# A change to a kernel

A Trainium2 kernel in raw Bass. Each change is traced through the code before it is run; then its result is given, and at the end why.

## The inputs

The reference program's inputs, by name, type and shape:

~~~text
x: float32 [8, 128, 128]
ctx_768: float32 [8, 77, 96]
g_xattn: float32 [2]
g_ffn: float32 [2]
L0_xattn_Wq: float32 [128, 1024]
L0_xattn_Wk: float32 [96, 1024]
L0_xattn_Wv: float32 [96, 1024]
L0_xattn_Wout: float32 [1024, 128]
L0_xattn_bout: float32 [128]
L0_ffn_Wr: float32 [128, 8]
L0_ffn_W1: float32 [8, 128, 512]
L0_ffn_W3: float32 [8, 128, 512]
L0_ffn_W2: float32 [8, 512, 128]
L1_xattn_Wq: float32 [128, 1024]
L1_xattn_Wk: float32 [96, 1024]
L1_xattn_Wv: float32 [96, 1024]
L1_xattn_Wo: float32 [1024, 128]
L1_xattn_bo: float32 [128]
L1_ffn_w_router: float32 [128, 8]
L1_ffn_w_gating: float32 [128, 8]
L1_ffn_w_gate: float32 [8, 128, 512]
L1_ffn_w_up: float32 [8, 128, 512]
L1_ffn_w_down: float32 [8, 512, 128]
~~~

## The kernel

This version passes the check below. Parts that the changes do not touch are left out, as marked.

~~~python
from contextlib import ExitStack
import numpy as np
import concourse.bass as bass
from concourse import mybir
F32 = mybir.dt.float32
F32R = mybir.dt.float32r
BF16 = mybir.dt.bfloat16
U32 = mybir.dt.uint32
ALU = mybir.AluOpType
ACT = mybir.ActivationFunctionType
AX = mybir.AxisListType
P = 128
D = 128
C = 96
B, S, M = 8, 128, 77
T = B * S
TT = T // P
KEYS = B * M
KT = -(-KEYS // P)
KLAST = KEYS - (KT - 1) * P
H0, DH0 = 8, 128
H1, DH1 = 16, 64
E, F = 8, 512
FT = F // P
TOPK = 2
CAP = max(1, -(-T * TOPK * 5 // (4 * E)))
SLOTS = E * CAP
EPS = 1e-5
BANK = 512
SCALE0 = 1.5 * DH0 ** -0.5
SCALE1 = DH1 ** -0.5
def f32(ap):
    return ap.bitcast(F32)
class Split:
    def __init__(self, hi, lo):
        self.hi, self.lo = hi, lo
    def __getitem__(self, at):
        return Split(self.hi[at], self.lo[at])
    def view(self, pattern, **sizes):
        return Split(self.hi.rearrange(pattern, **sizes), self.lo.rearrange(pattern, **sizes))
def matmul3(pe, out, lhsT, rhs, start=True, stop=True):
    pe.matmul(out, lhsT.hi, rhs.hi, start=start, stop=False)
    pe.matmul(out, lhsT.hi, rhs.lo, start=False, stop=False)
    return pe.matmul(out, lhsT.lo, rhs.hi, start=False, stop=stop)
class Core:
# ... lines 46 to 49 left out
    def sb(self, name, shape, dt=F32):
        return self.stack.enter_context(self.nc.sbuf_tensor("sb_" + name, shape, dt))
# ... lines 52 to 59 left out
def keep_busy(pe, g, bank, n):
    for _ in range(n):
        pe.matmul(g.psum[:, bank, :], g.warm[:, 0:P], g.warm[:], start=True, stop=True)
# ... lines 63 to 91 left out
def layernorm_apply(dve, x, moments, rstd, xn, done):
    for t in range(TT):
        dve.tensor_scalar(xn[:, t, :], x[:, t, :], moments[:, t, 0:1], rstd[:, t:t + 1],
                          ALU.subtract, ALU.mult).then_inc(done, 1)
def prepare0(core, g, io):
    nc = core.nc
    with ExitStack() as stack:
# ... lines 99 to 118 left out
        pe_done, hi_done, lo_done = c.sem("a_pe"), c.sem("a_hi"), c.sem("a_lo")
# ... lines 120 to 124 left out
        JOBS = V0 + KT
        WARM = {WQ: 14, QK: 8, KEY[0]: 4}
        def slot(j):
            return g.psum[:, 2 * (j % 4):2 * (j % 4) + 2, :].rearrange("p b n -> p (b n)")
        def evacuation(j):
# ... lines 130 to 142 left out
            if j < V0:
                half = ps.rearrange("p (b n) -> p b n", b=2)[:, :, 0:KEYS // 2]
                return half, g.keys0[:, KEY.index(j), :].view("p (b n) -> p b n", b=2), 1.0
# ... lines 146 to 165 left out
        def _(act):
# ... lines 167 to 171 left out
            for j in range(JOBS):
                if j == KEY[0]:
                    act.wait_ge(loaded["wout"], 16)
                    act.copy(wout_s.hi, wout[:]).then_inc(wout_hi, 1)
                ps, to, factor = evacuation(j)
                act.wait_ge(pe_done, j + 1)
                act.activation(to.hi, ps, ACT.Copy, scale=factor).then_inc(hi_done, 1)
            act.wait_ge(loaded["small"], 64)
            act.activation(g.gates[:], gates_raw[:], ACT.Tanh).then_inc(hi_done, 1)
        @block.gpsimd
        def _(pool):
# ... lines 183 to 192 left out
            for t in range(TT):
                pool.tensor_scalar(xn[:, t, :], g.x[:, t, :], moments[:, t, 0:1], rstd[:, t:t + 1],
                                   ALU.subtract, ALU.mult).then_inc(xn_done, 1)
        @block.vector
        def _(dve):
            step = Chain(dve, g.dve_steps)
            dve.memset(warm[:], 0.0).then_inc(warm_done, 1)
            for j in range(JOBS):
# ... lines 201 to 204 left out
                if j == KEY[0]:
                    dve.wait_ge(wout_hi, 1)
                    dve.tensor_tensor(wout_s.lo, wout[:], f32(wout_s.hi), ALU.subtract).then_inc(wout_lo, 1)
                ps, to, factor = evacuation(j)
                dve.wait_ge(hi_done, j + 1)
                if factor == 1.0:
                    dve.tensor_tensor(to.lo, ps, f32(to.hi), ALU.subtract).then_inc(lo_done, 1)
                else:
                    dve.scalar_tensor_tensor(out=to.lo, in0=ps, scalar=factor, in1=f32(to.hi),
                                             op0=ALU.mult, op1=ALU.subtract).then_inc(lo_done, 1)
        @block.tensor
        def _(pe):
            pe.wait_ge(warm_done, 1)
            for j in range(JOBS):
                ps = slot(j)
                wait(pe, lo_done, j - 3)
# ... lines 221 to 236 left out
                elif j == QK:
                    pe.wait_ge(lo_done, WK + 1)
                    for h in range(H0):
                        last = matmul3(pe, ps[0:C, h * D:(h + 1) * D], wkT[:, h, :], wqT[:, h, :])
                elif j == VO:
                    pe.wait_ge(lo_done, WV + 1)
# ... lines 243 to 249 left out
                elif j < V0:
                    pe.wait_ge(lo_done, QK + 1)
# ... lines 252 to 256 left out
                else:
                    pe.wait_ge(lo_done, VO + 1)
# ... lines 259 to 284 left out
def route_normalise(eng, g, t):
    r = g.route
    eng.wait_ge(r.rstd_done, t // PAIR + 1)
    eng.tensor_scalar(r.xn[:, t, :], g.x[:, t, :], g.moments[:, t, 0:1], r.rstd[:, t:t + 1],
                      ALU.subtract, ALU.mult).then_inc(r.xn_done, 1)
def route_turn(pe, g, p):
    r = g.route
    pe.wait_ge(r.xn_done, PAIR * (p + 1))
    for i in range(PAIR):
        last = pe.transpose(r.turned_ps[:, i * P:(i + 1) * P], r.xn[:, p * PAIR + i, :], g.ident[:])
    last.then_inc(r.turned, 1)
def route_copy(act, g, p):
    r = g.route
    act.wait_ge(r.turned, p + 1)
    act.copy(r.xnT[:], r.turned_ps).then_inc(r.turned_out, 1)
# ... lines 300 to 394 left out
def alloc_routing(core, g):
# ... lines 396 to 402 left out
    r.earlier, r.ones = core.sb("earlier", [P, P], BF16), core.sb("ones_bf", [P, P], BF16)
# ... lines 404 to 410 left out
        core.sb(n, [P, TOPK, TT]) for n in ("pos", "over", "slot_base", "where_to"))
    r.scatter_at = core.sb("scatter_at", [P, TOPK, TT], U32)
    (r.wr_loaded, r.const_done, r.biased, r.x_done, r.var_done, r.rstd_done, r.xn_done, r.turned, r.turned_out,
     r.logits_done, r.clipped, r.best_done, r.expert_done, r.chosen_done, r.read_done, r.counted_done, r.seen_done, r.pos_done, r.placed, r.at_done, r.scattered) = (
        core.sem("r_" + n) for n in (
            "wr", "const", "biased", "x", "var", "rstd", "xn", "turned", "turnedout", "logits", "clipped", "best", "expert",
# ... lines 417 to 419 left out
    bank = g.psum[:, 7, :]
    r.back_ps, r.turned_ps = bank[:, 0:PAIR * D], bank[:, PAIR * D:PAIR * D + PAIR * P]
    r.logits_ps = bank[:, 0:PAIR * E].rearrange("p (t e) -> p t e", e=E)
    def pos_ps(p):
        at = g.psum[:, 0, :] if p == TT // PAIR - 2 else bank
        return at[:, PAIR * E:2 * PAIR * E].rearrange("p (t e) -> p t e", e=E)
    r.pos_ps = pos_ps
def attention0(core, g, io):
    nc = core.nc
    with ExitStack() as stack:
# ... lines 430 to 438 left out
        turned, hi_done, lo_done = c.sem("b_turned"), c.sem("b_hi"), c.sem("b_lo")
        pv_done, out_done, back_done = (c.sem("b_" + n) for n in ("pv", "out", "back"))
# ... lines 441 to 444 left out
        half = KEYS // 2
        def scores(u):
            return g.psum[:, 2 * (u % 2):2 * (u % 2) + 2, 0:half]
        def turned_bank(i):
            return g.psum[:, 4 + i, :]
        out_ps = g.psum[:, 6, 0:2 * P]
# ... lines 451 to 464 left out
        def _(sp):
            sp.dma_start(r.wr[:], io["L0_ffn_Wr"]).then_inc(r.wr_loaded, 16)
            sp.dma_start(g.wo1[:], io["L1_xattn_Wo"].rearrange("(t p) d -> p t d", p=P)).then_inc(g.wo1_loaded, 16)
            for j, name in enumerate(("L1_xattn_Wq", "L1_xattn_Wk", "L1_xattn_Wv")):
# ... lines 469 to 532 left out
        def _(pe):
# ... lines 534 to 541 left out
            def step(turn, s):
                if exists(turn, s):
                    q = g.xnT[:, (turn * 2 + s % 2) * P:(turn * 2 + s % 2 + 1) * P]
                    wait(pe, exp_done, unit(turn, s - 1))
                    for b in range(2):
                        last = matmul3(pe, scores(s)[:, b, :], q,
                                       g.keys0[:, s // 2, b * half:(b + 1) * half])
                    last.then_inc(scores_done, 1)
                if exists(turn, s - 2):
# ... lines 551 to 554 left out
                    for i, (a, b) in enumerate(CHUNKS):
                        wait(pe, lo_done, unit(turn, u - 1) * 2 + i + 1)
# ... lines 557 to 559 left out
                        last.then_inc(turned, 1)
# ... lines 561 to 566 left out
                if s % 2 == 0 and exists(turn, s - 4):
                    pe.wait_ge(lo_done, unit(turn, s - 3) * 2 + 1)
# ... lines 569 to 571 left out
                if s % 2 == 1 and exists(turn, s - 5):
                    pe.wait_ge(lo_done, unit(turn, s - 4) * 2 + 2)
# ... lines 574 to 589 left out
            keep_busy(pe, g, 2, 10)
        @block.scalar
        def _(act):
            def step(turn, s):
                if s == 4 and exists(turn, s - 5):
                    act.wait_ge(pv_done, turn * H0)
                    act.copy(outT[:], out_ps).then_inc(out_done, 1)
                if exists(turn, s - 2):
# ... lines 598 to 600 left out
                    for i, (a, b) in enumerate(CHUNKS):
                        act.wait_ge(turned, unit(turn, u) * 2 + i + 1)
                        act.copy(weightsT[(u // 2) % 2].hi[:, a:b, u % 2, :],
                                 turned_bank(i)[:, 0:(b - a) * P].rearrange("p (k q) -> p k q", q=P)).then_inc(hi_done, 1)
                if exists(turn, s):
                    act.wait_ge(max_done, unit(turn, s + 1))
                    wait(act, turned, unit(turn, s - 3) * 2)
# ... lines 608 to 615 left out
        def _(dve):
            own = Own(dve, g.dve_steps)
            def step(turn, s):
# ... lines 619 to 623 left out
                if exists(turn, s - 2):
                    u = s - 2
                    for i, (a, b) in enumerate(CHUNKS):
                        dve.wait_ge(hi_done, unit(turn, u) * 2 + i + 1)
                        dve.tensor_tensor(weightsT[(u // 2) % 2].lo[:, a:b, u % 2, :],
                                          turned_bank(i)[:, 0:(b - a) * P].rearrange("p (k q) -> p k q", q=P),
                                          f32(weightsT[(u // 2) % 2].hi[:, a:b, u % 2, :]),
                                          ALU.subtract).then_inc(lo_done, 1)
# ... lines 632 to 681 left out
def load_expert(sp, io, names, e, raw, loaded, which=(0, 1, 2)):
# ... lines 683 to 702 left out
VALUE_JOBS = 2 * KT
EARLY_VALUES = 4
# ... lines 705 to 714 left out
def value_product(pe, g, n, ps):
    kt, odd = n // 2, n % 2
    for i in range(2):
        first = odd * (H1 // 2) + 4 * i
# ... lines 719 to 721 left out
def value_copy(act, g, n, ps):
    if n >= VALUE_RING:
        act.wait_ge(g.values_stored[n % VALUE_RING], values_stored_by(n - VALUE_RING))
    return act.copy(g.staged_values[n % VALUE_RING][0:value_rows(n)].rearrange("p h d -> p (h d)"),
                    ps[0:value_rows(n)].rearrange("p b n -> p (b n)"))
def store_values(sp, g, n):
    for b, k, rows, at in value_segments(n):
        sp.dma_start(g.values1[b].rearrange("(h o k) d -> o k h d", o=2, k=M)[n % 2, k:k + rows],
                     g.staged_values[n % VALUE_RING][at:at + rows]).then_inc(g.values_stored[n % VALUE_RING], 16)
def wait_values(sp, g, b):
    end = ((b + 1) * M - 1) // P * 2 + 2
    for n in range(max(0, end - VALUE_RING), end):
        sp.wait_ge(g.values_stored[n % VALUE_RING], values_stored_by(n))
def dispatch(core, g, io):
    nc = core.nc
    with ExitStack() as stack:
        c = core.scope(stack)
        wo = g.wo1
        wqT, wkT = c.split("wq1T", [P, H1 // 2, D]), c.split("wk1T", [P, H1 // 2, C])
        wvT, wo_s = c.split("wv1T", [P, H1 // 2, C]), c.split("wo1s", [P, H1 // 2, D])
# ... lines 742 to 746 left out
        pe_done, hi_done, lo_done = c.sem("c_pe"), c.sem("c_hi"), c.sem("c_lo")
        WV, WQ, WK, VO, VO_B, QK, QK_B = range(7)
        VALUES = 7
        JOBS = VALUES + EARLY_VALUES
        RAW = {WQ: (0, D), WK: (1, C), WV: (2, C)}
        RING = 3
        def slot(j):
            return g.psum[:, 2 * (j % RING):2 * (j % RING) + 2, :]
# ... lines 755 to 770 left out
        def _(sp):
# ... lines 772 to 778 left out
            for n in range(2):
                sp.wait_ge(hi_done, VALUES + n + 1)
                store_values(sp, g, n)
# ... lines 782 to 790 left out
        def _(act):
            def evacuate(j):
                act.wait_ge(pe_done, j + 1)
                if is_value(j):
                    value_copy(act, g, j - VALUES, slot(j)).then_inc(hi_done, 1)
                    return
                ps, to, factor = evacuation(j)
                act.activation(to.hi, ps, ACT.Copy, scale=factor).then_inc(hi_done, 1)
            act.wait_ge(g.wo1_loaded, 16)
            act.copy(wo_s.hi, wo[:]).then_inc(wo_hi, 1)
# ... lines 801 to 807 left out
            for j in range(VALUES, JOBS):
                evacuate(j)
        @block.vector
        def _(dve):
            step, own = Chain(dve, g.dve_steps), Own(dve, g.dve_steps)
            def evacuate(j):
                ps, to, factor = evacuation(j)
                dve.wait_ge(hi_done, j + 1)
                if factor == 1.0:
                    dve.tensor_tensor(to.lo, ps, f32(to.hi), ALU.subtract).then_inc(lo_done, 1)
                else:
                    for o in range(2):
                        last = dve.scalar_tensor_tensor(out=to.lo[:, o], in0=ps[:, o], scalar=factor,
                                                        in1=f32(to.hi[:, o]), op0=ALU.mult, op1=ALU.subtract)
                    last.then_inc(lo_done, 1)
# ... lines 823 to 829 left out
            dve.tensor_tensor(wo_s.lo, wo[:], f32(wo_s.hi), ALU.subtract).then_inc(wo_lo, 1)
# ... lines 831 to 842 left out
            dve.tensor_tensor(lead[:], r.top[:, :, 1], r.top[:, :, 0], ALU.subtract).then_inc(lead_done, 1)
# ... lines 844 to 856 left out
        def _(pe):
            def free(j):
                if is_value(j - RING):
                    pe.wait_ge(hi_done, j - RING + 1)
                elif j >= RING:
                    pe.wait_ge(lo_done, j - RING + 1)
            def turn_weights(j):
# ... lines 864 to 867 left out
                for i in range(H1 // 2):
# ... lines 869 to 872 left out
            def fold(j, lhs, rhs, part):
                free(j)
                for i in range(H1 // 4):
                    for odd in range(2):
                        at, pair = slice(odd * DH1, (odd + 1) * DH1), part * (H1 // 4) + i
# ... lines 878 to 882 left out
            keep_busy(pe, g, SPARE, 6)
            route_turn(pe, g, last_pair)
            keep_busy(pe, g, SPARE, 2)
            route_logits(pe, g, last_pair)
            turn_weights(WK)
            pe.wait_ge(lo_done, WV + 1)
            pe.wait_ge(wo_lo, 1)
            fold(VO, wvT, wo_s, 0)
            keep_busy(pe, g, SPARE, 1)
            route_count(pe, g, last_pair)
            keep_busy(pe, g, SPARE, 4)
            fold(VO_B, wvT, wo_s, 1)
            keep_busy(pe, g, SPARE, 6)
            pe.wait_ge(lo_done, WK + 1)
            fold(QK, wkT, wqT, 0)
            fold(QK_B, wkT, wqT, 1)
            pe.wait_ge(lo_done, VO_B + 1)
            for j in range(VALUES, JOBS):
                free(j)
                value_product(pe, g, j - VALUES, slot(j)).then_inc(pe_done, 1)
def experts0(core, g, io):
    nc = core.nc
    with ExitStack() as stack:
# ... lines 906 to 911 left out
        hid = [c.split(f"ehid{i}", [P, FT, CAP]) for i in range(2)]
# ... lines 913 to 918 left out
        turned, turned_hi, turned_lo = c.sem("d_turned"), c.sem("d_turnedhi"), c.sem("d_turnedlo")
# ... lines 920 to 931 left out
        def up_bank(f, which):
            return g.psum[:, 2 * (f % 2) + which, 0:CAP]
        def down_ps(i):
            return g.psum[:, 5 + i % 2, 0:CAP]
        turned_ps = g.psum[:, 4, 0:CAP]
        back_ps = g.psum[:, 7, 0:NT * D].rearrange("p (s d) -> p s d", d=D)
# ... lines 938 to 941 left out
        def _(sp):
            def load(e):
# ... lines 944 to 946 left out
                sp.wait_ge(turned, e - 1)
# ... lines 948 to 950 left out
            for e in range(2, E):
                if e < EARLY_VALUES:
                    store_values(sp, g, e)
                load(e)
        @block.gpsimd
        def _(pool):
            def low(i, n):
                i = i % 2
                return pool.tensor_tensor(parts[i][n].lo, raw[i][n][:], f32(parts[i][n].hi), ALU.subtract)
            def up_low(turn, i, n):
                e = turn * 2 + i
                wait(pool, up_done, (e - 1) * FT)
# ... lines 963 to 976 left out
        def _(act):
            def split_weight(turn, i, n):
# ... lines 979 to 981 left out
                if n == 0:
                    wait(act, up_done, (e - 1) * FT)
                if n == 2:
                    wait(act, down_done, e - 1)
                act.copy(parts[i % 2][n].hi, raw[i % 2][n][:]).then_inc(down_w_hi if n == 2 else up_w_hi, 1)
            def tokens_hi(turn, i):
                act.wait_ge(turned, turn * 2 + i + 1)
                act.copy(tokensT[i % 2].hi, turned_ps).then_inc(turned_hi, 1)
            def hidden_high(turn, i, f):
# ... lines 991 to 995 left out
                act.wait_ge(mult_done, e * FT + f + 1)
                act.copy(hid[i % 2].hi[:, f, :], hidden[f % 2][:]).then_inc(hid_hi, 1)
# ... lines 998 to 1002 left out
            def step(turn, i, ahead=True):
                e = turn * 2 + i
                for f in range(FT):
                    n = e * FT + f
                    if f == 0:
                        hidden_high(turn, i - 1, FT - 1)
# ... lines 1009 to 1013 left out
                    if f == 0:
                        split_weight(turn, i, 2)
                    else:
                        hidden_high(turn, i, f - 1)
                    if f == 1 and ahead:
                        split_weight(turn, i + 1, 1)
                    if f == 1 and ahead:
                        tokens_hi(turn, i + 1)
                    if f == 3:
                        store(turn, i - 2)
            for n in range(2):
                split_weight(0, 0, n)
            tokens_hi(0, 0)
            turns(step, act)
            hidden_high(E // 2, -1, FT - 1)
            for i in range(2):
                store(E // 2, i - 2)
        @block.vector
        def _(dve):
            def tokens_lo(turn, i):
                dve.wait_ge(turned_hi, turn * 2 + i + 1)
                dve.tensor_tensor(tokensT[i % 2].lo, turned_ps, f32(tokensT[i % 2].hi),
                                  ALU.subtract).then_inc(turned_lo, 1)
            def copy_down(turn, i):
                if before(turn, i):
                    return
                dve.wait_ge(down_done, turn * 2 + i + 1)
                dve.tensor_copy(down_out[:], down_ps(i)).then_inc(down_copied, 1)
            def copy_result(turn, i):
                if before(turn, i):
                    return
                e = turn * 2 + i
                dve.wait_ge(back_done, e + 1)
                wait(dve, stored[i % 2], CREDIT + (turn + (i // 2)) * 32)
                dve.tensor_copy(result[i % 2][0:FIRST, 0, :], back_ps[0:FIRST, 0, :])
                dve.tensor_copy(result[i % 2][0:LIKE, 1:NT, :], back_ps[0:LIKE, 1:NT, :]).then_inc(result_done, 1)
            def hidden_low(turn, i, f):
                if before(turn, i):
                    return
                dve.wait_ge(hid_hi, (turn * 2 + i) * FT + f + 1)
                dve.tensor_tensor(hid[i % 2].lo[:, f, :], hidden[f % 2][:], f32(hid[i % 2].hi[:, f, :]),
                                  ALU.subtract).then_inc(hid_lo, 1)
            def step(turn, i, ahead=True):
                e = turn * 2 + i
                for f in range(FT):
                    n = e * FT + f
                    if f == 0:
                        copy_down(turn, i - 2)
                        hidden_low(turn, i - 1, FT - 1)
                    if f == 2:
                        copy_result(turn, i - 2)
                    dve.wait_ge(silu_done, n + 1)
                    wait(dve, hid_lo, n - 1)
                    dve.tensor_tensor(hidden[f % 2][:], silu[f % 2][:], up_bank(f, 1), ALU.mult).then_inc(mult_done, 1)
                    if f == 2 and ahead:
                        tokens_lo(turn, i + 1)
                    if f > 0:
                        hidden_low(turn, i, f - 1)
            for i in range(2):
                dve.sem_inc(stored[i], CREDIT)
            dve.sem_inc(down_copied, 1)
            dve.wait_ge(w_loaded[0], 32)
            dve.wait_ge(up_w_hi, 2)
# ... lines 1077 to 1086 stand in the diff
                e = turn * 2 + i
                pe.wait_ge(r_loaded[i % 2], (turn + i // 2) * 32 + 32)
                wait(pe, turned_lo, e)
                wait(pe, up_done, (e - 1) * FT)
                for s, (a, b) in enumerate(TILES):
                    last = pe.transpose(turned_ps[:, a:b], rows[i % 2][0:b - a, s, :], g.ident[0:b - a, 0:b - a])
                last.then_inc(turned, 1)
            def down(turn, i, f):
                if before(turn, i):
                    return
                e = turn * 2 + i
                if f == 0:
                    pe.wait_ge(down_w_lo, e + 1)
                    wait(pe, down_copied, e)
                pe.wait_ge(hid_lo, e * FT + f + 1)
                last = matmul3(pe, down_ps(i), parts[i % 2][2][:, f * D:(f + 1) * D], hid[i % 2][:, f, :],
                               start=f == 0, stop=f == FT - 1)
                if f == FT - 1:
                    last.then_inc(down_done, 1)
            def back(turn, i):
                if before(turn, i):
                    return
                e = turn * 2 + i
                pe.wait_ge(down_copied, e + 2)
                wait(pe, result_done, e + 1)
                for s, (a, b) in enumerate(TILES):
                    last = pe.transpose(back_ps[0:b - a, s, :], down_out[:, a:b], g.ident[:])
                last.then_inc(back_done, 1)
            def step(turn, i, ahead=True):
                e = turn * 2 + i
                pe.wait_ge(up_w_lo, e * 2 + 2)
                pe.wait_ge(turned_lo, e + 1)
                for f in range(FT):
                    n = e * FT + f
                    wait(pe, mult_done, n - 1)
                    for which in range(2):
                        last = matmul3(pe, up_bank(f, which), parts[i][which][:, f * P:(f + 1) * P], tokensT[i])
                    last.then_inc(up_done, 1)
                    down(turn, i - 1, f)
                    if f == 0 and ahead:
                        transposes(turn, i + 1)
                    if f == 1:
                        back(turn, i - 2)
            pe.sem_inc(result_done, 1)
            transposes(0, 0)
# ... lines 1132 to 1140 stand in the diff
        c = core.scope(stack)
        gathered = c.sb("gathered", [P, TT, TOPK, D])
        xn = g.route.xn
        stats, moments = g.stats, g.moments
        var_eps, rstd = c.sb("ln_var2", [P, TT]), c.sb("ln_rstd2", [P, TT])
        gated_bias = c.sb("gated_bias", [P, D])
        HT = TT // 2
        got = [c.sem(f"v_gathered{t}") for t in range(TT)]
# ... lines 1149 to 1155 stand in the diff
        half_keys = KEYS // 2
        def key_slot(h):
            return g.psum[:, 2 * (h % RING):2 * (h % RING) + 2, :]
        value_slot = g.psum[:, 6:8, :]
        def keys(h):
# ... lines 1161 to 1167 stand in the diff
        @block.gpsimd
        def _(pool):
            def power(d):
                at = slice(d * HT, (d + 1) * HT)
                pool.wait_ge(var_done, d + 1)
                pool.tensor_tensor(rstd[:, at], var_eps[:, at], g.minus_half[:, at], ALU.pow).then_inc(rstd_done, 1)
            for i in range(2):
                pool.memset(g.raw_values[i][:, NT1 - 1, :], 0.0).then_inc(pad_done, 1)
            for i in range(2):
                pool.wait_ge(g.experts_stored[i], CREDIT + 32 * (E // 2))
            for t in range(TT):
                for k in range(TOPK):
                    pool.indirect_dma_start(
# ... lines 1181 to 1189 stand in the diff
                pool.tensor_tensor(g.x[:, t, :], g.x[:, t, :], gated_bias[:], ALU.add)
# ... lines 1191 to 1215 stand in the diff
            def keys_low(first, last):
                for h in range(first, last):
                    ps, to = keys(h)
                    dve.wait_ge(hi_done, KEY[h] + 1)
                    dve.tensor_tensor(to.lo, ps, f32(to.hi), ALU.subtract).then_inc(lo_done, 1)
            def variance(d):
                at = slice(d * HT, (d + 1) * HT)
                dve.tensor_scalar(var_eps[:, at], moments[:, at, 1], EPS, None, ALU.add).then_inc(var_done, 1)
            def normalise(d):
                dve.wait_ge(rstd_done, d + 1)
# ... lines 1226 to 1233 stand in the diff
                for k in range(TOPK):
                    step(dve.scalar_tensor_tensor(out=g.x[:, t, :], in0=gathered[:, t, k, :],
                                                  scalar=g.token_weights[:, k, t:t + 1], in1=g.x[:, t, :],
                                                  op0=ALU.mult, op1=ALU.add))
                step(dve.bn_stats(stats[:, t, :], g.x[:, t, :]))
                last = dve.bn_aggr(moments[:, t, :], stats[:, t, :])
# ... lines 1240 to 1251 stand in the diff
                for t in range(d * HT, (d + 1) * HT):
                    pe.wait_ge(xn_done, t + 1)
# ... lines 1254 to 1259 stand in the diff
                        pe.wait_ge(hi_done, VALUE[n - 1] + 1)
                    last = value_product(pe, g, EARLY_VALUES + n, value_slot)
                else:
                    h = KEY.index(j)
                    wait(pe, lo_done, h - RING + 1)
                    for b in range(2):
# ... lines 1266 to 1277 stand in the diff
def load_values(sp, g, b, i):
    rows = g.values1.rearrange("b n d -> (b n) d")[bass.ds(b * N1, N1), :]
    sp.dma_start(g.raw_values[i][:, 0:NT1 - 1, :],
                 rows[0:(NT1 - 1) * P, :].rearrange("(t p) d -> p t d", p=P)).then_inc(g.values_loaded[i], 16)
    sp.dma_start(g.raw_values[i][0:LAST1, NT1 - 1, :], rows[(NT1 - 1) * P:N1, :]).then_inc(g.values_loaded[i], 16)
def attention1(core, g, io):
    nc = core.nc
    with ExitStack() as stack:
        c = core.scope(stack)
        NT, LAST = NT1, LAST1
        CHUNKS = [(0, 4), (4, 8), (8, NT)]
        xnT, raw_values, values_loaded = g.xn1T, g.raw_values, g.values_loaded
        pad_done = c.sem("e_pad")
        one = NT * 2 * D
        values = [g.folds[:, i * one:(i + 1) * one].rearrange("p (t w d) -> p t w d", w=2, d=D) for i in range(2)]
        PAIRED = 12
        neg_max = c.sb("neg_max1", [P, H1])
        den, rden = c.sb("den1", [P, H1]), c.sb("rden1", [P, H1])
        weights = [c.sb(f"weights1_{i}", [P, NT * P]) for i in range(2)]
        by_head = [w[:, 0:N1].rearrange("p (h k) -> p h k", k=M) for w in weights]
        weightsT = Split(*(g.folds[:, 2 * one + i * NT * P:2 * one + (i + 1) * NT * P] for i in range(2)))
        v_hi, v_lo = c.sem("e_vhi"), c.sem("e_vlo")
        scores_done, max_done, sub_done, exp_done = (c.sem("e_" + n) for n in ("scores", "max", "sub", "exp"))
        biased_done = c.sem("e_biased")
        den_done, rden_done, norm_done = c.sem("e_den"), c.sem("e_rden"), c.sem("e_norm")
        turned, hi_done, lo_done = c.sem("e_turned"), c.sem("e_hi"), c.sem("e_lo")
        pv_done, x_part, x_done = c.sem("e_pv"), c.sem("e_xpart"), c.sem("e_x")
        HALF = PAIRED // 2
        GROUPS = [(0, 0, HALF), (1, HALF, PAIRED), (2, PAIRED, H1)]
        NC = len(CHUNKS)
        paired_ps = g.psum[:, 0:2, 0:HALF * M].rearrange("p b (h k) -> p b h k", k=M)
        other_ps = g.psum[:, 2, 0:(H1 - PAIRED) * M].rearrange("p (h k) -> p h k", k=M)
        def paired(by):
            return by[:, 0:PAIRED].rearrange("p (b h) -> p b h", b=2)
        def shifted(i):
            return by_head[i][:, 0:PAIRED, :].rearrange("p (b h) k -> p b h k", b=2)
        def chunk(p):
            a, z = CHUNKS[p]
            return g.psum[:, 3 + p, 0:(z - a) * P]
        def output(i):
            return g.psum[:, 6 + i, 0:2 * D]
        def value_high(i):
            return values[i][:, :, 0, :]
        def value_low(i):
            return values[i][:, :, 1, :]
        def turns(step, engine):
            for turn in range(B // 2 + 1):
                for i in range(2):
                    step(turn, i, turn < B // 2, turn > 0)
        def middle(turn, i, new):
            return (new or i == 0) and turn + i > 0
        def buffer_before(i):
            return (i - 1) % 2
        block = stack.enter_context(nc.Block())
        @block.sync
        def _(sp):
            def step(turn, i, new, old):
                if new and old:
                    b = turn * 2 + i
# ... lines 1337 to 1342 stand in the diff
        @block.gpsimd
        def _(pool):
            for i in range(2):
                pool.memset(weights[i][:, N1:NT * P], 0.0).then_inc(pad_done, 1)
            def step(turn, i, new, old):
                if not middle(turn, i, new):
                    return
                b = turn * 2 + i - 1
                j = buffer_before(i)
                pool.wait_ge(rden_done, b + 1)
                pool.tensor_tensor(by_head[j], by_head[j], rden[:].unsqueeze(2).to_broadcast([P, H1, M]),
                                   ALU.mult).then_inc(norm_done, 1)
                pool.wait_ge(v_hi, b + 1)
                pool.tensor_tensor(value_low(j), raw_values[j][:], f32(value_high(j)), ALU.subtract).then_inc(v_lo, 1)
            turns(step, pool)
        @block.scalar
        def _(act):
            def biased(b, i, a, z):
                for h in range(a, z):
                    last = act.activation(by_head[i][:, h, :], other_ps[:, h - PAIRED, :], ACT.Exp,
                                          bias=neg_max[:, h:h + 1], accum_out=den[:, h:h + 1])
                return last
            def step(turn, i, new, old):
                b = turn * 2 + i
                if old:
                    wait(act, pv_done, b - 1)
                    for p, (a, z) in enumerate(CHUNKS):
                        act.wait_ge(turned, (b - 2) * NC + p + 1)
                        act.copy(weightsT.hi[:, a * P:z * P], chunk(p)).then_inc(hi_done, 1)
                if middle(turn, i, new):
                    j = buffer_before(i)
                    act.wait_ge(values_loaded[j], (turn + i) * 32)
                    act.copy(value_high(j), raw_values[j][:]).then_inc(v_hi, 1)
                if new:
                    act.wait_ge(max_done, b + 1)
                    wait(act, turned, (b - 1) * NC)
                    biased(b, i, PAIRED, PAIRED + 2)
                    for p in range(2):
                        act.wait_ge(sub_done, 2 * b + p + 1)
                        act.activation(shifted(i)[:, p], shifted(i)[:, p], ACT.Exp).then_inc(exp_done, 1)
                    biased(b, i, PAIRED + 2, H1).then_inc(biased_done, 1)
            act.sem_inc(pv_done, 1)
            turns(step, act)
        @block.vector
        def _(dve):
            def normalise(b, i):
                for p in range(2):
                    dve.wait_ge(exp_done, 2 * b + p + 1)
                    dve.tensor_reduce(paired(den)[:, p], shifted(i % 2)[:, p], AX.X, ALU.add).then_inc(den_done, 1)
                dve.wait_ge(den_done, 2 * b + 2)
                dve.wait_ge(biased_done, b + 1)
                wait(dve, norm_done, b)
                dve.reciprocal(rden[:], den[:]).then_inc(rden_done, 1)
            def step(turn, i, new, old):
                b = turn * 2 + i
                if middle(turn, i, new):
                    normalise(b - 1, i - 1)
                if old:
                    for p, (a, z) in enumerate(CHUNKS):
                        dve.wait_ge(hi_done, (b - 2) * NC + p + 1)
                        dve.tensor_tensor(weightsT.lo[:, a * P:z * P], chunk(p), f32(weightsT.hi[:, a * P:z * P]),
                                          ALU.subtract).then_inc(lo_done, 1)
                if new:
                    dve.wait_ge(scores_done, b + 1)
                    dve.tensor_reduce(paired(neg_max), paired_ps, AX.X, ALU.max, negate=True)
                    dve.tensor_reduce(neg_max[:, PAIRED:H1], other_ps, AX.X, ALU.max, negate=True).then_inc(max_done, 1)
                    dve.wait_ge(max_done, b + 1)
                    wait(dve, turned, (b - 1) * NC)
# ... lines 1411 to 1428 left out
        def _(pe):
            def step(turn, i, new, old):
                b = turn * 2 + i
                if old:
                    pe.wait_ge(norm_done, b - 1)
                    for p, (a, z) in enumerate(CHUNKS):
# ... lines 1435 to 1437 left out
                        last.then_inc(turned, 1)
                if new:
                    q = xnT[:, b * P:(b + 1) * P]
                    wait(pe, sub_done, 2 * b)
                    for bank, a, z in GROUPS:
                        if bank == 2:
                            wait(pe, biased_done, b)
                        last = matmul3(pe, g.psum[:, bank, 0:(z - a) * M], q,
                                       g.keys1[:, b, a:z, :].view("p h k -> p (h k)"))
                    last.then_inc(scores_done, 1)
                if b < 2:
                    keep_busy(pe, g, 6, (10, 6)[b])
                if old:
                    pe.wait_ge(v_lo, b - 1)
                    wait(pe, x_done, b - 1)
                    if not new:
                        keep_busy(pe, g, 6 + i, 8 - 4 * i)
                    for p, (a, z) in enumerate(CHUNKS):
                        pe.wait_ge(lo_done, (b - 2) * NC + p + 1)
                        for t in range(a, z):
# ... lines 1458 to 1461 left out
                            last = pe.matmul(output(i)[:, 0:D], wT.lo, values[i][0:rows, t, 0, :],
# ... lines 1463 to 1467 left out
def experts1(core, g, io, out):
    nc = core.nc
    with ExitStack() as stack:
# ... lines 1471 to 1473 left out
        UNITS = FT * 2
# ... lines 1475 to 1480 left out
        both, bsum, rbsum = c.sb("both", [P, TT, E]), c.sb("bsum", [P, TT]), c.sb("rbsum", [P, TT])
# ... lines 1482 to 1486 left out
        hid = [c.split(f"fhid{i}", [P, FT, T]) for i in range(2)]
# ... lines 1488 to 1499 left out
        def up_bank(u, which):
            return g.psum[:, 2 * ((u + (u > 1)) % 3) + which, :]
        def down_bank(d):
            return g.psum[:, 6 + d, :]
        def half(d):
            return slice(d * HALF, (d + 1) * HALF)
        logits_ps = g.psum[:, 7, 0:TT * 2 * E].rearrange("p (t r e) -> p t r e", r=2, e=E)
        mixT_ps = g.psum[0:E * TT, 6, 0:P]
        def logitsT_ps(d):
            return g.psum[0:2 * E, 6 + d, :]
        def weight_high(act, i, n):
            return act.copy(parts[i % 2][n].hi, raw[i % 2][n][:])
        def weight_low(eng, i, n):
            return eng.tensor_tensor(parts[i % 2][n].lo, raw[i % 2][n][:], f32(parts[i % 2][n].hi),
                                      ALU.subtract)
# ... lines 1515 to 1517 left out
        xn_done, turned, x_hi, x_lo = (c.sem("f_" + n) for n in ("xn", "turned", "xhi", "xlo"))
        def turned_ps(d):
            return g.psum[:, d, :]
# ... lines 1521 to 1564 left out
        def _(pool):
            def step(turn, i, drain=False):
# ... lines 1567 to 1573 left out
                if not first(turn, i) and not drain:
                    for d in range(2):
                        pool.wait_ge(mixed_done, (e - 1) * 2 + d + 1)
                        wait(pool, sum_done, (e - 2) * 2 + d + 1)
                        pool.tensor_tensor(total[:, half(d)], total[:, half(d)], mixed[d][:],
# ... lines 1579 to 1592 left out
        def _(act):
# ... lines 1594 to 1601 left out
            def hidden_high(turn, i, u):
                act.wait_ge(mult_done, (turn * 2 + i) * UNITS + u + 1)
                act.copy(hid[i % 2].hi[:, u // 2, half(u % 2)], hidden[u % 2][:]).then_inc(hid_hi, 1)
# ... lines 1605 to 1629 left out
            act.copy(routers.hi, routers_raw[:]).then_inc(r_hi, 1)
            for d in range(2):
                act.wait_ge(turned, d + 1)
                act.copy(xnT.hi[:, half(d)], turned_ps(d)).then_inc(x_hi, 1)
            for d in range(2):
                act.wait_ge(logitsT_done, d + 1)
                act.copy(logitsT[:, half(d)], logitsT_ps(d)).then_inc(logitsT_out, 1)
# ... lines 1637 to 1641 left out
        def _(dve):
# ... lines 1643 to 1661 left out
            def hidden_low(turn, i, u):
                dve.wait_ge(hid_hi, (turn * 2 + i) * UNITS + u + 1)
                dve.tensor_tensor(hid[i % 2].lo[:, u // 2, half(u % 2)], hidden[u % 2][:],
                                  f32(hid[i % 2].hi[:, u // 2, half(u % 2)]), ALU.subtract).then_inc(hid_lo, 1)
            def step(turn, i, drain=False):
                e = turn * 2 + i
                for u in range(UNITS):
# ... lines 1669 to 1682 left out
                    if u in (2, 4) and not first(turn, i):
# ... lines 1684 to 1687 left out
                        dve.tensor_tensor(mixed[d][:], down_bank(d), spread[(i - 1) % 2][:, half(d)],
# ... lines 1689 to 1698 left out
            dve.tensor_tensor(routers.lo, routers_raw[:], f32(routers.hi), ALU.subtract).then_inc(r_lo, 1)
            dve.wait_ge(rstd_done, 1)
            layernorm_apply(dve, g.x, moments, rstd, xn, xn_done)
            for d in range(2):
                dve.wait_ge(x_hi, d + 1)
                dve.tensor_tensor(xnT.lo[:, half(d)], turned_ps(d), f32(xnT.hi[:, half(d)]),
                                  ALU.subtract).then_inc(x_lo, 1)
            dve.wait_ge(logits_done, 1)
            chain(dve.tensor_reduce(top[:], logits_ps, AX.X, ALU.max))
            dve.tensor_tensor(probs[:], logits_ps, top[:].unsqueeze(3).to_broadcast([P, TT, 2, E]),
                              ALU.subtract).then_inc(shifted, 1)
            turns(step, dve)
            for n in range(4):
# ... lines 1712 to 1714 left out
                dve.tensor_tensor(rows, g.psum[:, n, :].rearrange("p (t d) -> p t d", d=D), rows,
                                  ALU.add).then_inc(x_done, 1)
        @block.tensor
        def _(pe):
            def step(turn, i, drain=False):
# ... lines 1720 to 1722 left out
                for u in range(UNITS):
                    n = e * UNITS + u
                    if not drain:
                        wait(pe, mult_done, n - 1 if u in (2, 3) else n - 2)
                        for which in range(2):
                            f = u // 2
                            last = matmul3(pe, up_bank(u, which), parts[i][which][:, f * P:(f + 1) * P],
                                           xnT[:, half(u % 2)])
# ... lines 1731 to 1740 left out
                    if u in (1, 3) and not first(turn, i):
# ... lines 1742 to 1746 left out
                        for f in range(FT):
                            pe.wait_ge(hid_lo, (e - 1) * UNITS + 2 * f + d + 1)
                            last = matmul3(pe, down_bank(d), parts[(i - 1) % 2][2][:, f * D:(f + 1) * D],
                                           hid[(i - 1) % 2][:, f, half(d)], start=f == 0, stop=f == FT - 1)
                        last.then_inc(down_done, 1)
            keep_busy(pe, g, 5, 18)
            for t in range(TT):
                pe.wait_ge(xn_done, t + 1)
                last = pe.transpose(turned_ps(t // HT)[:, t % HT * P:(t % HT + 1) * P], xn[:, t, :], g.ident[:])
                if t % HT == HT - 1:
                    last.then_inc(turned, 1)
            pe.wait_ge(r_lo, 1)
            for d in range(2):
                pe.wait_ge(x_lo, d + 1)
                matmul3(pe, g.psum[:, 6 + d, :], routers, xnT[:, half(d)]).then_inc(logitsT_done, 1)
            turns(step, pe)
            pe.wait_ge(mult_done, E * UNITS)
            for d in range(2):
                pe.wait_ge(sum_done, (E - 2) * 2 + d + 1)
                for t in range(HT):
                    at = d * HALF + t * P
                    last = pe.transpose(g.psum[:, d, t * P:(t + 1) * P], total[:, at:at + P], g.ident[:])
                last.then_inc(back_done, 1)
            for d in range(2):
                pe.wait_ge(mixed_done, (E - 1) * 2 + d + 1)
                for t in range(HT):
                    last = pe.transpose(g.psum[:, 2 + d, t * P:(t + 1) * P], mixed[d][:, t * P:(t + 1) * P], g.ident[:])
                last.then_inc(back_done, 1)
def alloc(core, nc):
# ... lines 1776 to 1778 left out
    g.psum = core.stack.enter_context(nc.psum_tensor("ps_all", [P, 8, BANK], F32))
# ... lines 1780 to 1802 left out
    g.values1 = nc.dram_tensor("values1", [B, H1 * M, D], F32, kind="Internal").ap()
# ... lines 1804 to 1807 left out
    g.wo1, g.wo1_loaded = core.sb("wo1", [P, H1 // 2, D]), core.sem("ld_wo1")
# ... lines 1809 to 1812 left out
def flamingo(nc, io, out):
# ... lines 1814 to 1816 left out
    with ExitStack() as stack:
        core = Core(nc, stack)
# ... lines 1819 to 1826 left out
        with ExitStack() as layer1:
            c1 = core.scope(layer1)
            g.folds = c1.sb("folds", [P, 4 * H1 * D], F32R)
            part = [g.folds[0:C, i * H1 * D:(i + 1) * H1 * D] for i in range(4)]
            g.qk1 = Split(part[0], part[1]).view("p (a o i d) -> p a o i d", a=2, o=2, d=D)
            g.vo1 = Split(part[2], part[3]).view("p (h d) -> p h d", d=D)
            g.staged_values = [c1.sb(f"vstage{i}", [P, H1 // 2, D]) for i in range(VALUE_RING)]
# ... lines 1834 to 1836 left out
            g.xn1T = c1.split("xn1T", [D, T])
            g.raw_values = [c1.sb(f"vraw{i}", [P, NT1, D]) for i in range(2)]
            g.keys1 = c1.split("keys1", [D, B, H1, M])
# ... lines 1840 to 1860 left out
~~~

## The check

Each version is built for the chip and then run in the instruction-level simulator with its race detector on. The run must end, and the outputs must be finite and agree with the reference within bounds. A version can fail by a data race, a semaphore race, a deadlock, NaN or inf, wrong values, a read of memory that it has not written, or a refusal by the build. The simulator fills memory that was never written with NaN and refuses most reads of bytes that still belong to an earlier tile. The race detector takes semaphore waits and drains, with what follows from them, as order. Queue order serves between TensorE's matmuls and transposes, except in the row-tile case below; on another engine it does not order a compute instruction's write after an earlier compute instruction's read, whatever the distance. It also counts as data races, when nothing orders them, two engines on one PSUM bank and 32-partition quadrant, reads included; two matmuls from different row tiles of one tiling mode into one bank and quadrant; and two Pool instructions in which different Q7 cores both read or both write the same 16 partitions, the cores being counted from each operand's start partition. A wait on an engine's compute instruction covers its earlier compute instructions. Most reads of SBUF or PSUM bytes last written under another tensor's name are refused, padding included.

## Change 1, to the kernel above

~~~diff
--- before.py
+++ after.py
@@ -1077,10 +1077,11 @@
             dve.tensor_tensor(parts[0][1].lo, raw[0][1][:], f32(parts[0][1].hi), ALU.subtract).then_inc(up_w_lo, 1)
             tokens_lo(0, 0)
             turns(step, dve)
+            copy_down(E // 2, -2)
             hidden_low(E // 2, -1, FT - 1)
-            for i in range(2):
-                copy_down(E // 2, i - 2)
-                copy_result(E // 2, i - 2)
+            copy_result(E // 2, -2)
+            copy_down(E // 2, -1)
+            copy_result(E // 2, -1)
         @block.tensor
         def _(pe):
             def transposes(turn, i):
@@ -1132,9 +1133,12 @@
             keep_busy(pe, g, 5, 6)
             turns(step, pe)
             for f in range(FT):
+                if f == FT - 1:
+                    back(E // 2, -2)
                 down(E // 2, -1, f)
-            for i in range(2):
-                back(E // 2, i - 2)
+            keep_busy(pe, g, 4, 3)
+            back(E // 2, -1)
+            keep_busy(pe, g, 4, 8)
 def combine(core, g, io):
     nc = core.nc
     with ExitStack() as stack:
@@ -1149,7 +1153,7 @@
         pe_done, hi_done, lo_done = c.sem("v_pe"), c.sem("v_hi"), c.sem("v_lo")
         var_done, rstd_done, bias_done, pad_done = (c.sem("v_" + n) for n in ("var", "rstd", "bias", "pad"))
         xn_done, turned, x_hi = c.sem("v_xn"), c.sem("v_turned"), c.sem("v_xhi")
-        VALUE = [4 + 3 * n for n in range(VALUE_JOBS - EARLY_VALUES)]
+        VALUE = [4, 7, 10, 13, 17, 21]
         JOBS = H1 + len(VALUE)
         KEY = [j for j in range(JOBS) if j not in VALUE]
         RING = 3
@@ -1161,7 +1165,7 @@
             return key_slot(h)[:, :, 0:half_keys].rearrange("p n (b k) -> p n b k", k=M), \
                 g.keys1[:, :, h, :].view("p (n b) k -> p n b k", n=2)
         def turned_ps(d):
-            return g.psum[:, 6 + d, :]
+            return g.psum[:, 2 + d, :]
         def half(d):
             return slice(d * T // 2, (d + 1) * T // 2)
         block = stack.enter_context(nc.Block())
@@ -1181,9 +1185,8 @@
                         out=gathered[:, t, k, :], out_offset=None, in_=g.expert_out,
                         in_offset=bass.IndirectOffsetOnAxis(ap=g.gather_at[:, k, t:t + 1], axis=0)
                     ).then_inc(got[t], 16)
-                if t == TT - 3:
-                    power(0)
-            power(1)
+            for d in range(2):
+                power(d)
             pool.wait_ge(bias_done, 1)
             for t in range(TT):
                 pool.wait_ge(xn_done, t + 1)
@@ -1191,25 +1194,24 @@
         @block.sync
         def _(sp):
             sp.wait_ge(pad_done, 2)
-            for n, j in enumerate(VALUE):
-                sp.wait_ge(hi_done, j + 1)
-                store_values(sp, g, EARLY_VALUES + n)
-                if n == 3:
-                    for b in range(2):
-                        wait_values(sp, g, b)
-                        load_values(sp, g, b, b)
+            for b in range(2):
+                wait_values(sp, g, b)
+                load_values(sp, g, b, b)
         @block.scalar
         def _(act):
+            def rows_high(d):
+                act.wait_ge(turned, d + 1)
+                act.copy(g.xn1T.hi[:, half(d)], turned_ps(d)).then_inc(x_hi, 1)
             for j in range(JOBS):
+                if j == JOBS - 1:
+                    rows_high(0)
                 act.wait_ge(pe_done, j + 1)
                 if j in VALUE:
                     value_copy(act, g, EARLY_VALUES + VALUE.index(j), value_slot).then_inc(hi_done, 1)
                 else:
                     ps, to = keys(KEY.index(j))
                     act.copy(to.hi, ps).then_inc(hi_done, 1)
-            for d in range(2):
-                act.wait_ge(turned, d + 1)
-                act.copy(g.xn1T.hi[:, half(d)], turned_ps(d)).then_inc(x_hi, 1)
+            rows_high(1)
         @block.vector
         def _(dve):
             step = Chain(dve, g.dve_steps)
@@ -1226,8 +1228,11 @@
                 for t in range(d * HT, (d + 1) * HT):
                     dve.tensor_scalar(xn[:, t, :], g.x[:, t, :], moments[:, t, 0:1], rstd[:, t:t + 1],
                                       ALU.subtract, ALU.mult).then_inc(xn_done, 1)
+            def rows_low(d):
+                dve.wait_ge(x_hi, d + 1)
+                dve.tensor_tensor(g.xn1T.lo[:, half(d)], turned_ps(d), f32(g.xn1T.hi[:, half(d)]), ALU.subtract)
             dve.tensor_scalar(gated_bias[:], g.bias1[:], g.gates[:, 1:2], None, ALU.mult).then_inc(bias_done, 1)
-            KEYS_BY = (3, 5, 7, 9, 11, 13, 15, 15)
+            KEYS_BY = (4, 6, 8, 10, 12, 14, 14, 15)
             for t in range(TT):
                 keys_low(KEYS_BY[t - 1] if t else 0, KEYS_BY[t])
                 dve.wait_ge(got[t], 16 * TOPK)
@@ -1240,12 +1245,11 @@
                 if t % HT == HT - 1:
                     step(last)
                     variance(t // HT)
-            normalise(0)
+            for d in range(2):
+                normalise(d)
+            rows_low(0)
             keys_low(KEYS_BY[-1], H1)
-            normalise(1)
-            for d in range(2):
-                dve.wait_ge(x_hi, d + 1)
-                dve.tensor_tensor(g.xn1T.lo[:, half(d)], turned_ps(d), f32(g.xn1T.hi[:, half(d)]), ALU.subtract)
+            rows_low(1)
         @block.tensor
         def _(pe):
             def turn(d):
@@ -1254,6 +1258,9 @@
                     last = pe.transpose(turned_ps(d)[:, t % HT * P:(t % HT + 1) * P], xn[:, t, :], g.ident[:])
                 last.then_inc(turned, 1)
             for j in range(JOBS):
+                if j == JOBS - 1:
+                    pe.wait_ge(lo_done, H1 - 2)
+                    turn(0)
                 if j in VALUE:
                     n = VALUE.index(j)
                     if n > 0:
@@ -1266,12 +1273,9 @@
                         last = matmul3(pe, key_slot(h)[:, b, 0:half_keys], g.qk1[:, h // 8, h % 2, h % 8 // 2, :],
                                        g.ctxT[:, b * half_keys:(b + 1) * half_keys])
                 last.then_inc(pe_done, 1)
-            pe.wait_ge(lo_done, H1)
-            pe.wait_ge(hi_done, JOBS)
-            keep_busy(pe, g, 0, 4)
-            for d in range(2):
-                turn(d)
-                keep_busy(pe, g, 0, 6)
+            keep_busy(pe, g, 0, 3)
+            turn(1)
+            keep_busy(pe, g, 0, 6)
 N1 = H1 * M
 NT1 = -(-N1 // P)
 LAST1 = N1 - (NT1 - 1) * P
@@ -1337,6 +1341,8 @@
                     wait_values(sp, g, b)
                     sp.wait_ge(v_lo, b - 1)
                     load_values(sp, g, b, i)
+            for n in range(EARLY_VALUES, VALUE_JOBS):
+                store_values(sp, g, n)
             for i in range(2):
                 load_expert(sp, io, LAYER1_EXPERTS, i, g.expert_w[i], g.expert1_w_loaded[i])
             turns(step, sp)
~~~

### Trace

1. Hunks in order.
- experts0 vector tail: the drain becomes `copy_down(E // 2, -2)`, `hidden_low`, `copy_result(-2)`, `copy_down(-1)`, `copy_result(-1)`. It touches down_out, result and banks 5, 6 and 7.
- experts0 tensor tail: `back(E // 2, -2)` moves inside the `down` loop at f=3, and `keep_busy` on bank 4 is added around `back(E // 2, -1)`.
- combine VALUE: becomes `[4, 7, 10, 13, 17, 21]`.
- combine `turned_ps`: moves from banks 6, 7 to banks 2, 3.
- combine gpsimd: both `power` calls now follow all gathers.
- combine sync: the late `store_values` calls go, and the two loads stay.
- combine scalar: `rows_high(0)` runs before job 21 and `rows_high(1)` after it.
- combine vector: new KEYS_BY; both normalises, then `rows_low(0)`, `keys_low` for the last head, `rows_low(1)`.
- combine tensor: `turn(0)` runs before job 21 behind `lo_done >= H1 - 2`. The tail waits on `lo_done` H1 and `hi_done` JOBS are removed, and `keep_busy(pe, g, 0, 3)`, `turn(1)`, `keep_busy(pe, g, 0, 6)` follow.
- attention1 sync: stores 4 to 9 are issued first.

2. experts0 drain: can it lock? DVE `copy_down(4,-2)` is e=6 and waits `down_done >= 7`. PE issued down for e=6 inside step (3,1), so this is met, and `down_copied` becomes 1+7=8. `hidden_low(4,-1,3)` is e=7 and raises `hid_lo` to 32. PE down f=0..2 needs `down_copied` 7 and `hid_lo` up to 31. At f=3 `back(e=6)` needs `down_copied` 8 and `result_done` 7. The latter is the initial 1 plus results e=0..5, and e=5 was copied at f==2 of step (3,1). `back_done` reaches 7, so `copy_result(e=6)` runs. PE down f=3 then gives `down_done` 8, and `copy_down(e=7)` gives `down_copied` 9. `back(e=7)` needs 9 and `result_done` 8, and both arrive. There is no cycle.

3. Is down_out overwritten before the transpose has read it? `copy_down(e=7)` follows `copy_result(e=6)`, which waits `back_done >= 7` from the last transpose of e=6. The accumulation for e=7 lies in `down_ps(-1)`, bank 5+1=6, and back writes bank 7, so the open group is undisturbed.

4. Does `keep_busy(pe, g, 4, 3)` hit live data? Bank 4 holds turned_ps, last filled for e=7. PE's step for e=7 did `pe.wait_ge(turned_lo, e + 1)`, that is 8. DVE's `tokens_lo` had itself waited on `turned_hi`. Both readers had finished, and that wait closes the question.

5. combine jobs. KEYS=616, KT=5, VALUE_JOBS=10, six late value jobs, JOBS=22. KEY is 0-3, 5, 6, 8, 9, 11, 12, 14, 15, 16, 18, 19, 20. Hence h=13 is job 18, h=14 job 19, h=15 job 20, and job 21 is value n=5. Slots: h=13 in banks 2, 3; h=14 in banks 4, 5; h=15 in banks 0, 1.

6. Does `turn(0)` into bank 2 meet a reader of h=13? `pe.wait_ge(lo_done, H1 - 2)` asks for 14, so `keys_low` for h=0..13 is complete, and each of those waited on the matching `hi_done`. Banks 2 and 3 are then free of both readers. That also covers `turn(1)` in bank 3.

7. Is there a cycle around `rows_high(0)`? ACT needs `turned` 1, so PE needs `xn_done` for t=0..3 and `lo_done` 14. KEYS_BY gives DVE h=0..13 by t=5 and h=14 at t=7, before the normalises. h=14 needs `hi_done` 20, which ACT gives at job 19 without `turned`. Pool issues every gather, then `power(0)` and `power(1)`; DVE's variances for both halves come out of the t loop. No circular wait shows here. `rows_low(0)` waits `x_hi` 1, so ACT and DVE do not read bank 2 together.

8. Removed stores: does `value_copy` still find its ring slot? Of the late n=4..9, those with `n >= VALUE_RING` wait on store n-VALUE_RING. Stores 0..3 are already issued in dispatch and experts0; the others now come in attention1. With a ring of 6 or more, n=9 needs store 3 or earlier. A shorter ring would have n=9 waiting on a store issued after this block. The line defining VALUE_RING is left out, so this stays undecided. The loads for b=0 and b=1 wait on jobs up to end=2 and end=4, which are early stores. In attention1 the stores precede `turns(step, sp)`, so `wait_values` for b=3 (end=6) up to b=7 (end=10) comes after them.

9. Removed tail waits: what protects bank 0 now? After job 20 (h=15, two halves in banks 0 and 1), PE runs `pe.wait_ge(lo_done, H1 - 2)`, `turn(0)`, then job 21, whose wait is `pe.wait_ge(hi_done, VALUE[n - 1] + 1)` = 18. It writes banks 6, 7. Next comes `keep_busy(pe, g, 0, 3)`, whose body is `pe.matmul(g.psum[:, bank, :], ...)`: it writes all 128 partitions and all 512 columns of bank 0.

10. Who still reads bank 0? DVE's `keys_low(KEYS_BY[-1], H1)` is h=15 and reads `ps` from banks 0 and 1 after `hi_done >= 21`. It stands after `rows_low(0)`, which needs `x_hi` 1, which needs PE's `turn(0)`. So it can only begin after `turn(0)`, while PE goes on to job 21 and the filler without waiting. PE's strongest known facts are `lo_done >= 14`, `xn_done >= 4` and `hi_done >= 18`. None reaches `lo_done` 16.

11. Does `xn_done` bring h=15 along indirectly? DVE's `normalise` precedes `keys_low` for h=15, so even `xn_done` 8 says nothing of it. ACT's copy of h=15 at job 20 raises `hi_done` to 21. Before `normalise`, DVE had only waited for 20, through h=14. So neither ACT's nor DVE's read of bank 0 is ordered before the filler's write. The removed `pe.wait_ge(lo_done, H1)` was the order that covered them.

12. Could the quadrant or the columns separate them? The Trainium skill's PSUM page says TensorE writes against ScalarE or VectorE reads in one bank and quadrant collide even at disjoint columns. Here the bytes themselves overlap, in all quadrants. The filler also uses `start=True` and overwrites the product, so the low half of keys1 for h=15 may be taken from warm's zeros.

13. Weighing. The unordered bank 0 access holds on every schedule, because no wait exists between the filler and the readers. A lock through the ring is only possible and depends on an unseen line; in that case ACT would stop at job 21 for n=9, which does not hold PE back from the filler. Wrong key values are a consequence of the same overlap. The forecast is a data race in combine: PE's `keep_busy` on bank 0 against the ACT and DVE reads of head 15.

Verdict before the run: it fails with a data race (chance of passing: 4 in 100).

### Result

The version failed with a data race.

~~~text
PsumBankConflict: PSUM bank conflict (core 0): PE WRITE(ps_all) and the earlier Activation READ(ps_all) both use PSUM bank 0, partitions 0-31, and nothing orders them: the earlier instruction is Activation instruction #372 and engine PE is only synchronized with Activation instructions through #371.
Prior Instruction I-5220 : ACT TensorCopy wait:S[v_pe]>=21 out=[dt.float32r@sb_keys1_hi_set+1155:[[9856, 128], [1232, 8], [1, 77]]] in=[dt.float32@ps_all_set:[[4096, 128], [512, 2], [1, 308]]]  update:S[v_hi]++1
Current Instruction I-5506 :  PE Matmult out=[dt.float32@ps_all_set:[[4096, 128], [1, 512]]] in=[dt.bfloat16@sb_warm_set:[[512, 128], [1, 512]], dt.bfloat16@sb_warm_set:[[512, 128], [1, 128]]] start_tensor_calc=True stop_tensor_calc=True tile_size=(128, 128) tile_position=(0, 0) 
~~~

## Trying a fix

Steps 9 to 11 found it: I-5506 is the first filler on bank 0, and ACT #372, I-5220, is the job 20 copy of head 15, beyond PE's known #371. Filler needs drained banks: 3 after `lo_done >= 14`, then 4 after `turn(1)`; a wait would idle PE.

~~~diff
--- before.py
+++ after.py
@@ -1274,7 +1274,7 @@
                                        g.ctxT[:, b * half_keys:(b + 1) * half_keys])
                 last.then_inc(pe_done, 1)
-            keep_busy(pe, g, 0, 3)
+            keep_busy(pe, g, 3, 3)
             turn(1)
-            keep_busy(pe, g, 0, 6)
+            keep_busy(pe, g, 4, 6)
 N1 = H1 * M
 NT1 = -(-N1 // P)
~~~

Bank 3 last held head 13, covered by `lo_done >= 14`, and `turn(1)` overwrites it in queue order. Bank 4 held head 14, whose DVE read precedes both normalises, so `xn_done >= 8` covers it and the ACT copy behind it. No wait or count is added. The residual risk is the unseen VALUE_RING, since a ring below 6 would deadlock at the removed stores; a ring of 6 is likely. Chance of passing: 85 in 100.

The patched version passed the check.

The run confirms the bank choice: no wait is added, and the early `turn(0)` and both fillers stay. It cures the fault and gives up no part of the change; the patched version was not run on a chip. The ring of 6 was a guess at a left-out line; the pass shows only that no lock arises. "a wait would idle PE" was not timed. No other printed place needs mending, and no hunk was tested alone.

## Why change 1 failed

Two engines on one PSUM bank and 32-partition quadrant need an order, as the check and the Trainium skill's PSUM page say. Before the change, `pe.wait_ge(lo_done, H1)` and `pe.wait_ge(hi_done, JOBS)` stood before the filler. A chip is exposed: that page gives an error with wrong reads for overlap, and a filler landing before DVE's read would spoil `to.lo` (not run).

The trace in hindsight. The forecast was right; steps 9 to 11 decided it.

Step 10 is false in "PE's strongest known facts are `lo_done >= 14`, ... `hi_done >= 18`": `normalise(0)` follows head 14's `keys_low`, so `xn_done` 4 implies `lo_done` 15 and `hi_done` 20. The finding stands, since head 15 needs 16 and 21.

Step 13 is false in "ACT would stop at job 21 for n=9" as a claim about every shorter ring: that fits a ring of 5; with 4, n=8 stops job 17, head 13 is never copied, and PE's `pe.wait_ge(lo_done, H1 - 2)` would hold it before the filler.

Step 8 rested on the unprinted VALUE_RING; the patched version keeps those stores in attention1 and passed, so no such lock occurs. Step 12's "warm's zeros" assumes that `g.warm` is the cleared `warm`.

To carry over. When a wait before a matmul, a filler included, is removed, or a reader of its bank is moved behind other work, find the last reader of that bank on every engine and check that PE's remaining waits, with what they imply, cover it.
